# A change to a kernel

A Trainium2 kernel in raw Bass. Each change is traced through the code before it is run; then its result is given, and at the end why.

## The inputs

From the reference program:

~~~python
kernel_name = 'mk_seq_preln_d1_jaxref_r4_96f8ed'
_drawn_inputs = setup_inputs
def setup_inputs(seed: int=0):
    np.random.seed(seed)
    _w = jnp.asarray
    def _L0_attn_setup():
        import jax, jax.numpy as jnp
        import numpy as np
        B, T, D = (2, 512, 256)
        H = 16
        HD = D // H
        WINDOW = 128
        N_GLOBAL = 1
        SCALE = 1.0 / np.sqrt(HD)
        def _attend_mask(T):
            idx = jnp.arange(T)
            dist = jnp.abs(idx[:, None] - idx[None, :])
            attend = dist <= WINDOW
            glb = idx < N_GLOBAL
            attend = attend | glb[:, None] | glb[None, :]
            return attend
        key = jax.random.key(seed)
        ks = jax.random.split(key, 5)
        scale_w = 1.0 / np.sqrt(D)
        return {'x': jax.random.normal(ks[0], (B, T, D), dtype=jnp.float32), 'Wq': jax.random.normal(ks[1], (D, D), dtype=jnp.float32) * scale_w, 'Wk': jax.random.normal(ks[2], (D, D), dtype=jnp.float32) * scale_w, 'Wv': jax.random.normal(ks[3], (D, D), dtype=jnp.float32) * scale_w, 'Wo': jax.random.normal(ks[4], (D, D), dtype=jnp.float32) * scale_w}
    _L0_attn_in = _L0_attn_setup()
    def _L0_ffn_setup():
        import jax, jax.numpy as jnp
        import numpy as np
        def _bitlinear(x, w_latent):
            scale = jax.lax.stop_gradient(jnp.clip(jnp.mean(jnp.abs(w_latent), axis=1, keepdims=True), 1e-05, None))
            tern = jnp.clip(jnp.round(w_latent / scale), -1.0, 1.0)
            w = w_latent + jax.lax.stop_gradient(tern - w_latent)
            return x @ (w * scale).T
        key = jax.random.key(seed)
        ks = jax.random.split(key, 6)
        dim, hidden, rank = (256, 1024, 16)
        B, S = (4, 1024)
        x = jax.random.normal(ks[0], (B, S, dim), dtype=jnp.float32)
        w_fc = 0.02 * jax.random.normal(ks[1], (hidden, dim), dtype=jnp.float32)
        w_proj = 0.02 * jax.random.normal(ks[2], (dim, hidden), dtype=jnp.float32)
        u = 0.02 * jax.random.normal(ks[3], (hidden, rank), dtype=jnp.float32)
        v = 0.02 * jax.random.normal(ks[4], (rank, dim), dtype=jnp.float32)
        fast_b = jax.random.normal(ks[5], (rank, rank), dtype=jnp.float32)
        gate = jnp.float32(0.05)
        return {'x': x, 'fast_b': fast_b, 'w_fc': w_fc, 'w_proj': w_proj, 'u': u, 'v': v, 'gate': gate}
    _L0_ffn_in = _L0_ffn_setup()
    _d = {'L0_attn_x': _L0_attn_in['x'], 'L0_attn_Wq': _L0_attn_in['Wq'], 'L0_attn_Wk': _L0_attn_in['Wk'], 'L0_attn_Wv': _L0_attn_in['Wv'], 'L0_attn_Wo': _L0_attn_in['Wo'], 'L0_ffn_fast_b': _L0_ffn_in['fast_b'], 'L0_ffn_w_fc': _L0_ffn_in['w_fc'], 'L0_ffn_w_proj': _L0_ffn_in['w_proj'], 'L0_ffn_u': _L0_ffn_in['u'], 'L0_ffn_v': _L0_ffn_in['v'], 'L0_ffn_gate': _L0_ffn_in['gate']}
    _x0 = _d['L0_attn_x']
    _d['L0_attn_x'] = jax.random.normal(jax.random.fold_in(jax.random.key(seed), 1), (4, 2048, 256), dtype=_x0.dtype)
    del _x0
    return _d
def setup_inputs(seed=0):
    import zlib
    import numpy as np
    out = dict(_drawn_inputs(seed))
    spreads = {}
    factors = {'L0_ffn_fast_b': 8.0, 'L0_ffn_u': 8.0, 'L0_ffn_v': 8.0}
    for name, (base, spread) in spreads.items():
        noise = np.random.default_rng([zlib.crc32(name.encode()), seed]).standard_normal(out[name].shape)
        drawn = base * np.exp(spread * noise) if base else spread * noise
        out[name] = jnp.asarray(drawn.astype(out[name].dtype))
    for name, factor in factors.items():
        out[name] = (out[name] * factor).astype(out[name].dtype)
    return out
~~~

## The kernel

This version passes the check below. Parts that the changes do not touch are left out, as marked.

~~~python
from contextlib import ExitStack
import numpy as np
import concourse.bass as bass
from concourse import mybir
ACT = mybir.ActivationFunctionType
ALU = mybir.AluOpType
AX = mybir.AxisListType
F32 = mybir.dt.float32
F32R = mybir.dt.float32r
BF16 = mybir.dt.bfloat16
P = 128
B, T, D = 4, 2048, 256
H, HD = 16, 16
# ... lines 14 to 17 left out
KT = D // P
GT = 512
TB = GT // P
G = N // GT
GB = T // GT
VW = HD + 1
VROW = H * VW
# ... lines 25 to 28 left out
DMA = 16
# ... lines 30 to 36 left out
NQ = 4
# ... lines 38 to 45 left out
KROW = T // P * KPITCH
WINDOW = 3 * KPITCH
class Group:
    def __init__(self, g):
        self.g, self.par, self.half = g, g % 2, g // 2
        self.ring, self.turn = g % 4, g // 4
        self.batch, self.of_batch = g // GB, g % GB
# ... lines 53 to 58 left out
def step(body, i):
    body(lambda lag: Group(i - lag) if 0 <= i - lag < G else None)
def identity(pool, tile, sem):
    pool.memset(tile, 1.0).then_inc(sem, 1)
    pool.wait_ge(sem, 1)
    pool.affine_select(out=tile, in_=tile, compare_op=ALU.is_equal, fill=0.0, base=0,
                       pattern=[[-1, P]], channel_multiplier=1).then_inc(sem, 1)
class Norm:
    def __init__(self, nc, ctx, name, outer=None, powers=0):
# ... lines 68 to 81 left out
        self.s_step, self.s_sd, self.s_back, self.s_shift, self.s_scaled, self.s_power = (
            (outer or ctx).enter_context(nc.semaphore(f"{name}_{n}")) for n in ("step", "sd", "back", "shift", "scaled", "power"))
# ... lines 84 to 93 left out
    def spread(self, v, q):
        par, base = q.par, q.g * 3
        v.wait_ge(self.s_step, base + 1)
# ... lines 97 to 99 left out
        v.wait_ge(self.s_step, base + 2)
# ... lines 101 to 104 left out
    def rstd(self, v, q):
        par, base = q.par, q.g * 5
        v.wait_ge(self.s_sd, q.g + 1 - self.powers)
        v.reciprocal(self.r0[:], self.sd[:, par, :]).then_inc(self.s_back, 1)
        v.wait_ge(self.s_back, base + 1)
        v.tensor_tensor(self.t0[:], self.ve[:, par, :], self.r0[:], ALU.mult).then_inc(self.s_back, 1)
        v.wait_ge(self.s_back, base + 2)
        v.tensor_tensor(self.t0[:], self.t0[:], self.r0[:], ALU.mult).then_inc(self.s_back, 1)
        v.wait_ge(self.s_back, base + 3)
        v.tensor_scalar(self.t0[:], self.t0[:], -0.5, 1.5, ALU.mult, ALU.add).then_inc(self.s_back, 1)
        v.wait_ge(self.s_back, base + 4)
# ... lines 116 to 121 left out
    def rstd_power(self, v, q):
        ve = self.ve[:, q.par, :]
        for step, out in enumerate((self.r0[:], self.rs[:, q.par])):
            v.wait_ge(self.s_power, 4 * step + 2)
            v.tensor_tensor(self.t0[:], ve, self.r0[:], ALU.mult).then_inc(self.s_power, 1)
            v.wait_ge(self.s_power, 4 * step + 3)
            v.tensor_tensor(self.t0[:], self.t0[:], self.r0[:], ALU.mult).then_inc(self.s_power, 1)
            v.wait_ge(self.s_power, 4 * step + 4)
            v.tensor_scalar(self.t0[:], self.t0[:], -0.5, 1.5, ALU.mult, ALU.add).then_inc(self.s_power, 1)
            v.wait_ge(self.s_power, 4 * step + 5)
# ... lines 132 to 140 left out
    def root_eps(self, a, q):
        a.wait_ge(self.s_step, q.g * 3 + 3)
        a.activation(self.sd[:, q.par, :], self.mv[:, q.par, :, 1], ACT.Sqrt, bias=self.eps[:, 0:1]
                     ).then_inc(self.s_sd, 1)
    def factor_begin(self, v, q):
        base = q.g * 3
        v.wait_ge(self.s_sd, q.g + 1)
        v.reciprocal(self.r0[:], self.sd[:, q.par, :]).then_inc(self.s_back, 1)
        v.wait_ge(self.s_back, base + 1)
        v.scalar_tensor_tensor(out=self.t0[:], in0=self.mv[:, q.par, :, 1], scalar=EPS, in1=self.r0[:],
                               op0=ALU.add, op1=ALU.mult).then_inc(self.s_back, 1)
    def factor_end(self, v, q):
        base = q.g * 3
        v.wait_ge(self.s_back, base + 2)
        v.scalar_tensor_tensor(out=self.t0[:], in0=self.t0[:], scalar=-0.5, in1=self.r0[:],
                               op0=ALU.mult, op1=ALU.mult).then_inc(self.s_back, 1)
        v.wait_ge(self.s_back, base + 3)
        v.scalar_tensor_tensor(out=self.rs[:, q.par], in0=self.t0[:], scalar=1.5, in1=self.r0[:],
                               op0=ALU.add, op1=ALU.mult).then_inc(self.s_shift, 1)
        v.wait_ge(self.s_shift, q.g * 2 + 1)
        v.scalar_tensor_tensor(out=self.shift[:, q.par], in0=self.mv[:, q.par, :, 0], scalar=-1.0,
                               in1=self.rs[:, q.par], op0=ALU.mult, op1=ALU.mult).then_inc(self.s_shift, 1)
# ... lines 163 to 169 left out
    def scale(self, v, x, xn, q, blocks):
        par = q.par
        v.wait_ge(self.s_back, q.g * 5 + 5)
        for t in blocks:
            ins = v.tensor_scalar(xn[:, t, :], x[:, t, :], self.mv[:, par, t, 0:1], self.rs[:, par, t:t + 1],
                                  ALU.subtract, ALU.mult)
# ... lines 176 to 182 left out
        ins = pe.matmul(out, lhs_lo[k], rhs_hi[k], start=False, stop=(k == n - 1))
    return ins
def block_mask(pool, tile, groups, size, base, sem, value=1.0):
# ... lines 186 to 188 left out
    pool.affine_select(out=tile, in_=tile, compare_op=ALU.is_ge, fill=0.0, base=base,
                       pattern=[[-size, groups]], channel_multiplier=1).then_inc(sem[0], 1)
    pool.wait_ge(sem[0], start + 2)
    pool.affine_select(out=tile, in_=tile, compare_op=ALU.is_ge, fill=0.0, base=size - 1 - base,
                       pattern=[[size, groups]], channel_multiplier=-1).then_inc(sem[0], 1)
    sem[1] = start + 3
def stage_project(nc, x, attn_w, q_dram, k_dram, va_dram, o_dram, weights, sh):
    NB, QR, VS = T // P, 32, VROW + VW
    with ExitStack() as ctx:
        def sb(name, shape, dt=F32):
            return ctx.enter_context(nc.sbuf_tensor(f"p_{name}", shape, dt))
        def sem(name):
            return ctx.enter_context(nc.semaphore(f"p_{name}"))
        xb = sb("x", [P, 4, TB, D])
        xn = sb("xn", [P, 2, TB, D])
        xt_hi = sb("xt_hi", [P, 2, KT, GT], F32R)
        w_in = sb("w_in", [P, 3, KT, D])
        wt_hi = sb("wt_hi", [P, 2, KT, D], F32R)
        wt_lo = sb("wt_lo", [P, 2, KT, D], F32R)
        wv_hi = sb("wv_hi", [P, B, KT, D + H], F32R)
        wv_lo = sb("wv_lo", [P, B, KT, D + H], F32R)
        wq_t = sb("wq_t", [P, KT, D])
# ... lines 211 to 214 left out
        x0_t = sb("x0_t", [P, KT, B])
        head_of = sb("head_of", [P, KT, H])
        q0 = sb("q0", [P, KT, B])
        q0_d = sb("q0_diag", [P, KT, B, H])
# ... lines 219 to 221 left out
        ident = sb("ident", [P, P])
# ... lines 223 to 226 left out
        own = sb("own", [P, H, VW])
        seq_of = sb("seq_of", [P, B])
        m_tok, m_neg, m_diag = sb("m_tok", [P, B * H]), sb("m_neg", [B * H, 1]), sb("m_diag", [B * H, B * H])
        w0 = sb("w0", [P, B, NB, H])
        rden = sb("rden", [P, 1])
        picked = sb("picked", [P, H, VW])
        row, s_row = sh.row, sh.s_row0
        banks = [ctx.enter_context(nc.psum_tensor(f"p_bank{i}", [P, GT], F32)) for i in range(8)]
        t_bank, qk_bank, v_bank = banks[0:2], banks[2:6], banks[6:8]
        w_bank, x0_bank = (banks[2], banks[4], banks[6]), banks[7]
        c_bank = x0_bank[:, P:2 * P]
        turn_bank, over_bank, sum_bank, total_bank = banks[0], banks[1], banks[2], banks[3]
# ... lines 239 to 245 stand in the diff
        s_x = [sem(f"x_in{i}") for i in range(4)]
        s_t, s_hi, s_lo = sem("turned"), sem("xt_hi"), sem("xt_lo")
        s_qk, s_v = sem("qk"), sem("v")
        s_high, s_rest, s_mid, s_low, s_vout = (
            sem("high"), sem("rest"), sem("mid"), sem("low"), sem("v_out"))
        s_gap, s_key0, s_one = sem("gap"), sem("key0"), sem("one")
        s_qout, s_kout, s_vstored = [sem("q_out0"), sem("q_out1")], [sem("k_out0"), sem("k_out1")], sem("v_stored")
        s_mask = sem("mask")
# ... lines 254 to 256 left out
        x_v = x.rearrange("b (g t p) d -> (b g) p t d", t=TB, p=P)
        v_of = va[:].rearrange("p (b n) e -> p b n e", b=B)
        s0_of = v_of[:, :, :, VROW:VROW + H]
        LN, LF, LT, LP = 1, 2, 3, 4
# ... lines 261 to 263 left out
                return q_parts[:, q.par, u, place, :].rearrange("p (n e) -> p n e", e=P)
            return k_parts[:, q.par, u - KT, place, :].rearrange("p (n e) -> p n e", e=KPITCH)[:, :, 1:KPITCH]
        def blocks(bank):
            return bank[:].rearrange("p (n e) -> p n e", e=P)
        block = ctx.enter_context(nc.Block())
# ... lines 269 to 281 stand in the diff
                    sh.load_unit(sp, Unit(0), q_dram, k_dram)
                if q := at(LP):
                    rows = q_dram[bass.ds(q.g, 1)].rearrange("a i d s h m t -> (a i d) s (h m t)")
                    for part, done in ((HIGH, s_high), (MID, s_mid), (LOW, s_low)):
# ... lines 286 to 288 left out
                    rows = k_dram[bass.ds(q.g, 1)].rearrange("a i d s h m t -> (a i d) s (h m t)")
# ... lines 290 to 293 left out
                    sp.dma_start(va_dram[bass.ds(q.g * GT, GT), :].rearrange("(t p) n -> p t n", p=P),
                                 va[:, bass.ds(q.g * TB, TB), 0:VROW]).then_inc(s_vstored, DMA)
# ... lines 296 to 306 left out
        def _(pool):
            identity(pool, ident[:], s_id)
            count = [s_mask, 0]
            for k in range(KT):
                block_mask(pool, head_of[:, k, :], H, HD, k * P, count, QSCALE)
            pool.memset(va[:, :, 0:VROW].rearrange("p n (h e) -> p n h e", e=VW)[:, :, :, HD:VW], 1.0
                        ).then_inc(s_ones, 1)
            block_mask(pool, seq_of[:], B, QR, 0, count)
# ... lines 315 to 332 stand in the diff
                        pool.wait_ge(s_mid, q.g * 4 + u + 1)
                        pool.tensor_tensor(part_of(q, u, LOW), rest[:, u, :].rearrange("p (n e) -> p n e", e=P),
                                           part_of(q, u, MID), ALU.subtract).then_inc(s_low, 1)
                        if u < KT:
# ... lines 337 to 340 left out
                        if q.of_batch == 0:
                            wait(pool, s_gap, (q.g - 1) * KT + m + 1)
                            pool.tensor_tensor(key0[:, m, :], keys[:, :, 0, 1], one[:], ALU.mult).then_inc(s_key0, 1)
                            pool.wait_ge(s_key0, q.batch * KT + m + 1)
# ... lines 345 to 350 stand in the diff
            pool.wait_ge(s_v, G * TB)
            sh.pool_zeros(pool)
# ... lines 353 to 377 stand in the diff
                def turn():
                    if q := at(LT):
                        pe.wait_ge(norm.s_scaled, q.g + 1)
                        for k in range(KT):
                            wait(pe, s_lo, (q.g - 1) * KT + k + 1)
                            for t in range(TB):
                                ins = pe.transpose(t_bank[k][:, t * P:t * P + P],
                                                   xn[:, q.par, t, k * P:k * P + P], ident[:])
# ... lines 386 to 391 left out
                for u in range(2 * KT):
                    if u == KT + 1:
                        turn()
                    if q:
# ... lines 396 to 401 stand in the diff
                if q:
                    if q.g == 0:
# ... lines 404 to 410 stand in the diff
                        three_pass(pe, v_bank[t % 2][:, 0:D + H], [a[:, cut] for a in xh], [a[:, cut] for a in xl],
# ... lines 412 to 423 stand in the diff
            weights.pe_wo(pe)
            pe.wait_ge(s_vout, G * TB)
            weights.pe_w1(pe, 0)
            pe.wait_ge(s_rv, 1)
            pe.transpose(turn_bank[0:B * H, 0:P], m_tok[:], ident[:]).then_inc(s_rpe, 1)
# ... lines 429 to 434 stand in the diff
                    ins = pe.matmul(sum_bank[QR * b:QR * b + H, 0:VROW], w0[:, b, n, :], v_of[:, b, n, 0:VROW],
                                    start=(n == 0), stop=(n == NB - 1))
            ins.then_inc(s_rpe, 1)
            pe.wait_ge(s_rv, 7)
            pe.matmul(total_bank[0:B, 0:VROW], seq_of[:], picked[:].rearrange("p h e -> p (h e)"),
                      start=True, stop=True).then_inc(s_rpe, 1)
        @block.scalar
# ... lines 442 to 450 stand in the diff
                                         w_bank[w][:, k * D:(k + 1) * D].rearrange("p (i h d) -> p i h d", d=HD, h=NQ),
                                         ACT.Copy)
                ins.then_inc(s_whi, 1)
            def body(at):
                q, t, f = at(LP), at(LT), at(LF)
                def high(u):
# ... lines 457 to 459 left out
                    act.activation(part_of(q, u, HIGH), blocks(qk_bank[u]), ACT.Copy,
                                   scale=QSCALE if u < KT else 1.0).then_inc(s_high, 1)
                def mid(u):
                    act.wait_ge(s_rest, q.g * 4 + u + 1)
                    act.activation(part_of(q, u, MID), rest[:, u, :].rearrange("p (n e) -> p n e", e=P), ACT.Copy
                                   ).then_inc(s_mid, 1)
                def v(b):
                    act.wait_ge(s_v, q.g * TB + b + 1)
                    act.activation(va[:, bass.ds(q.g * TB + b, 1), :].rearrange("p a (h e) -> p (a h) e", e=VW)
                                   [:, :, 0:HD],
                                   v_bank[b % 2][:, 0:D + H].rearrange("p (h e) -> p h e", e=HD),
                                   ACT.Copy).then_inc(s_vout, 1)
                if t:
                    wait(act, s_t, (t.g - 2) * KT + KT)
# ... lines 474 to 480 stand in the diff
                if q:
                    high(1)
                if t:
# ... lines 484 to 489 stand in the diff
                        act.wait_ge(s_t, t.g * KT + k + 1)
                        act.activation(xt_hi[:, t.par, k, :], t_bank[k][:], ACT.Copy).then_inc(s_hi, 1)
                if q:
                    mid(0)
                    high(3)
                    if q.g == 0:
                        act.wait_ge(s_ones, 1)
                    v(0)
                    mid(1)
                    v(1)
                    mid(2)
                    v(2)
                    mid(3)
# ... lines 503 to 516 stand in the diff
            weights.act_w1(act, 0)
            weights.act_w1(act, 1)
            act.wait_ge(s_rv, 4)
            act.activation(w0[:].rearrange("p b n h -> p (b n h)"), w0[:].rearrange("p b n h -> p (b n h)"), ACT.Exp
# ... lines 521 to 527 stand in the diff
            dve.wait_ge(s_x0v, 1)
            dve.bn_aggr(x0_mv[:], x0_stats[:]).then_inc(s_x0v, 1)
            dve.wait_ge(s_x0v, 2)
            dve.tensor_scalar(x0_ve[:], x0_mv[:, 1:2], EPS, None, ALU.add).then_inc(s_x0v, 1)
            dve.wait_ge(s_x0sd, 1)
            dve.reciprocal(x0_r0[:], x0_sd[:]).then_inc(s_x0v, 1)
            dve.wait_ge(s_x0v, 4)
            dve.tensor_tensor(x0_t0[:], x0_ve[:], x0_r0[:], ALU.mult).then_inc(s_x0v, 1)
            dve.wait_ge(s_x0v, 5)
            dve.tensor_tensor(x0_t0[:], x0_t0[:], x0_r0[:], ALU.mult).then_inc(s_x0v, 1)
            dve.wait_ge(s_x0v, 6)
            dve.tensor_scalar(x0_t0[:], x0_t0[:], -0.5, 1.5, ALU.mult, ALU.add).then_inc(s_x0v, 1)
            dve.wait_ge(s_x0v, 7)
            dve.tensor_tensor(x0_rs[:], x0_t0[:], x0_r0[:], ALU.mult).then_inc(s_x0v, 1)
# ... lines 542 to 548 stand in the diff
                        w_bank[w][:, k * D:(k + 1) * D].rearrange("p (i h d) -> p i h d", d=HD, h=NQ),
                        wt_hi[:, w, k].bitcast(F32).rearrange("p (i d h) -> p i h d", d=HD, h=NQ), ALU.subtract)
                ins.then_inc(s_wlo, 1)
            def token_maxima(b):
                return dve.tensor_reduce(m_tok[:, b * H:(b + 1) * H], s0_of[:, b].rearrange("p n h -> p h n"), AX.X, ALU.max)
# ... lines 554 to 559 stand in the diff
                    if u < KT:
                        ins = dve.scalar_tensor_tensor(out=rest[:, u, :], in0=qk_bank[u][:], scalar=QSCALE,
                                                       in1=q_parts[:, q.par, u, PLACE[0][HIGH], :],
                                                       op0=ALU.mult, op1=ALU.subtract)
                    else:
                        ins = dve.tensor_tensor(rest[:, u, :].rearrange("p (n e) -> p n e", e=P), blocks(qk_bank[u]),
                                                part_of(q, u, HIGH), ALU.subtract)
# ... lines 567 to 569 left out
                if first:
                    dve.wait_ge(s_x[n.ring], (n.turn + 1) * DMA)
                    norm.blocks(dve, xb[:, n.ring], n, (0,))
                if f:
                    norm.factor_begin(dve, f)
                if q:
                    rest_of(1)
                if f:
# ... lines 578 to 583 stand in the diff
                        dve.tensor_tensor(xt_lo[:, t.par, k, :], t_bank[k][:],
                                          xt_hi[:, t.par, k, :].bitcast(F32), ALU.subtract).then_inc(s_lo, 1)
                if first:
                    norm.blocks(dve, xb[:, n.ring], n, (1,))
                if q:
                    rest_of(3)
                if first:
                    norm.blocks(dve, xb[:, n.ring], n, (2, 3))
                    norm.aggregate(dve, n)
# ... lines 593 to 595 left out
                if q and q.of_batch == 1 and q.batch:
                    dve.wait_ge(s_vout, q.batch * GB * TB)
                    token_maxima(q.batch - 1)
            for i in range(LT):
                step(body, i)
            dve.wait_ge(s_x0pe, 1)
            dve.tensor_copy(x0_t[:].rearrange("p k b -> p (k b)"), x0_bank[:, 0:KT * B]).then_inc(s_x0v, 1)
            w_low(0)
# ... lines 604 to 624 stand in the diff
            for i in range(LP, G + LP):
                step(body, i)
            dve.wait_ge(s_vout, G * TB)
            token_maxima(B - 1).then_inc(s_rv, 1)
            dve.wait_ge(s_rpe, 1)
            dve.tensor_reduce(m_neg[:], turn_bank[0:B * H, 0:P], AX.X, ALU.max, negate=True).then_inc(s_rv, 1)
            dve.wait_ge(s_rv, 2)
            dve.tensor_scalar(m_diag[:], ident[0:B * H, 0:B * H], m_neg[:, 0:1], None, ALU.mult).then_inc(s_rv, 1)
            dve.wait_ge(s_rpe, 2)
            for b in range(B):
                ins = dve.tensor_tensor(w0[:, b], s0_of[:, b],
                                        over_bank[:, b * H:(b + 1) * H].unsqueeze(1).broadcast_to([P, NB, H]), ALU.add)
# ... lines 637 to 641 left out
            dve.wait_ge(s_mask, MASKS)
            dve.reciprocal(rden[:], sum_bank[:, HD:VW]).then_inc(s_rv, 1)
            dve.wait_ge(s_rv, 5)
            dve.scalar_tensor_tensor(out=picked[:].rearrange("p h e -> p (h e)"), in0=sum_bank[:, 0:VROW],
                                     scalar=rden[:, 0:1], in1=own[:].rearrange("p h e -> p (h e)"),
                                     op0=ALU.mult, op1=ALU.mult).then_inc(s_rv, 2)
            dve.wait_ge(s_rpe, 4)
            dve.tensor_copy(row[:], total_bank[0:B, 0:VROW].rearrange("b (h e) -> b h e", h=H)[:, :, 0:HD]
# ... lines 650 to 659 left out
        body(lambda lag, i=i: Unit(i - lag) if 0 <= i - lag < UNITS else None)
# ... lines 661 to 663 left out
HEAD_COLS = 3 * GT
CUT_AHEAD, CUT_BEHIND, CUT_STEP = 0, 2, 3
# ... lines 666 to 669 left out
TURN_OF_M, TURN_OF_S, TURN_BANKS = 2, 5, 3
TURN_OF_TILE = tuple(j + (j >= TURN_OF_M) + (j >= TURN_OF_S - 1) for j in range(TILES))
# ... lines 672 to 681 left out
def in_group(gi, kb):
    return not (gi == 0 and kb == -1) and not (gi == GB - 1 and kb == TB)
class Weights:
    WORDS = 4 * KT * HID // 2 + 2 * KT * D + HID + 2 * KT * P + 2 * D + MH
    def __init__(self, nc, outer, wo, fast_b, w_fc, w_proj, u, v, gate):
        def sem(name):
            return outer.enter_context(nc.semaphore(f"w_{name}"))
# ... lines 689 to 700 left out
        self.s_u, self.s_mag, self.s_fill = sem("u"), sem("mag"), sem("fill")
# ... lines 702 to 705 left out
    def begin(self, nc, ctx, ident, ones, ring):
        def sb(name, shape, dt=F32):
            return ctx.enter_context(nc.sbuf_tensor(f"z_{name}", shape, dt))
        self.nc, self.ident, self.ones, self.ring = nc, ident, ones, ring
# ... lines 710 to 720 left out
        self.ident, self.ring = ident, ring
# ... lines 722 to 787 left out
    def dve_ternary(self, dve, w, half, nhalf, done, n):
# ... lines 789 to 793 left out
        dve.tensor_tensor(self.below[:], w, nhalf.broadcast_to([P, D]), ALU.is_lt).then_inc(self.s_low, 1)
# ... lines 795 to 797 left out
    def dve_low(self, dve):
# ... lines 799 to 812 left out
        dve.tensor_tensor(self.v_t[:, :, 0, 32:32 + RANK], self.v_low[:],
                          self.v_t[:, :, 0, 0:RANK].bitcast(F32), ALU.subtract).then_inc(self.s_lo, 1)
        dve.wait_ge(self.s_pc, 1)
        dve.tensor_tensor(self.wo_lo[:].rearrange("p k n -> p (k n)"), self.ring[0][:],
                          self.wo_hi[:].bitcast(F32).rearrange("p k n -> p (k n)"), ALU.subtract).then_inc(self.s_lo, 1)
# ... lines 818 to 862 left out
    def act_wo(self, act):
        act.wait_ge(self.s_pt, 1)
        act.activation(self.wo_hi[:].rearrange("p k n -> p (k n)"), self.ring[0][:], ACT.Copy).then_inc(self.s_pc, 1)
    def act_w1(self, act, n):
        k, c = n // 2, n % 2 * GT
        act.wait_ge(self.s_pt, 3 + n)
        act.activation(self.w1_t[:, k, c:c + GT], self.ring[(2 + n) % 4][:], ACT.Copy).then_inc(self.s_pc, 1)
    def act_u(self, act, n):
        act.wait_ge(self.s_pt, 7 + n)
        act.activation(self.u_t[:, n * GT:(n + 1) * GT], self.ring[2 + n][:], ACT.Copy).then_inc(self.s_pc, 1)
# ... lines 873 to 877 left out
    def act_mag(self, act):
        act.wait_ge(self.s_pt, 13)
        act.activation(self.mag_row[:], self.ring[0][:], ACT.Copy).then_inc(self.s_pc, 1)
class Shared:
    def __init__(self, nc, outer, ctx, row, band, weights_words):
        def sb(name, shape, dt=F32):
            return ctx.enter_context(nc.sbuf_tensor(f"e_{name}", shape, dt))
        def sem(name):
            return outer.enter_context(nc.semaphore(f"e_{name}"))
        self.nc, self.row, self.band = nc, row, band
        with ExitStack() as place:
            def over(name, shape, dt=F32):
                return place.enter_context(nc.sbuf_tensor(f"f_{name}", shape, dt))
            fill = NQ * KROW // 2 - 4 * TB * D
# ... lines 892 to 913 left out
        self.ident = sb("ident", [P, P])
# ... lines 915 to 932 left out
        self.s_band, self.s_zero, self.s_ones = sem("band"), sem("zero"), [sem(f"ones{q}") for q in range(UPG)]
# ... lines 934 to 951 left out
    def pool_band(self, pool):
# ... lines 953 to 955 left out
        for cols, sign in ((slice(1, KPITCH), 1), (slice(2 * KPITCH + 1, WINDOW), -1)):
            ins = pool.affine_select(out=band[:, cols], in_=band[:, cols], compare_op=ALU.is_ge, fill=NEG,
                                     base=0, pattern=[[sign, P]], channel_multiplier=-sign)
# ... lines 959 to 962 left out
    def ones_filled(self, eng, q):
        eng.memset(self.kt[q][SLOT_ROWS:P].bitcast(F32), TWO_ONES).then_inc(self.s_ones[q], 1)
# ... lines 965 to 970 left out
    def act_sums_read(self, act, u):
# ... lines 972 to 974 left out
        act.activation(self.turned[:, u.upar],
                       self.turn[TURN_OF_S % TURN_BANKS][:].rearrange("p (t h e) -> p t h e", t=TB, h=NQ)
                       [:, :, :, 0:VW], ACT.Copy).then_inc(self.s_s_read, 1)
# ... lines 978 to 980 left out
def stage_attend(nc, outer, block, q_dram, k_dram, va_dram, o_dram, sh, weights, feed):
    with ExitStack() as ctx:
        def sb(name, shape, dt=F32):
            return ctx.enter_context(nc.sbuf_tensor(f"a_{name}", shape, dt))
        def sem(name):
            return outer.enter_context(nc.semaphore(f"a_{name}"))
        kt, qw, ident, sums, turned, p0, t0, den, rden, num, ob = (
# ... lines 988 to 1000 left out
        s_init, s_ident, s_gate0 = sem("init"), sem("ident"), sem("gate0")
        s_zero, s_ones, s_load = sh.s_zero, sh.s_ones, sh.s_load
# ... lines 1003 to 1062 left out
        def _(pool):
# ... lines 1064 to 1066 left out
            pool.affine_select(out=gate0[:], in_=gate0[:], compare_op=ALU.is_gt, fill=0.0, base=-P,
                               pattern=[[0, NQ], [P, TB]], channel_multiplier=1).then_inc(s_gate0, 1)
# ... lines 1069 to 1071 left out
            for q in range(1, UPG):
                pool.wait_ge(s_ones[q], 1)
            def cut(u, half, side):
# ... lines 1075 to 1078 left out
                pool.affine_select(out=blocks, in_=blocks, compare_op=ALU.is_ge, fill=0.0, base=0,
                                   pattern=[[0, NQ // 2 * HEAD_COLS // P // CUT_STEP], [sign, P]],
                                   channel_multiplier=-sign).then_inc(s_cut, 1)
# ... lines 1082 to 1130 left out
        def _(pe):
            def body(at):
# ... lines 1133 to 1169 left out
                def score_bank(n):
# ... lines 1171 to 1173 left out
                    if n == 0:
                        if us.n == 0:
                            pe.wait_ge(s_init, 3)
                        if us.n < UPG:
                            pe.wait_ge(s_ones[us.hq], 1)
# ... lines 1179 to 1242 left out
        def _(act):
            act.wait_ge(s_ident, 2)
            act.activation(kt[0][SLOT_ROWS:P].bitcast(F32).rearrange("p h t -> p (h t)"),
                           ident[SLOT_ROWS:P, 0:1].broadcast_to([P - SLOT_ROWS, NQ * KROW // 2]), ACT.Copy,
                           bias=TWO_ONES, scale=0.0).then_inc(s_ones[0], 1)
# ... lines 1248 to 1253 left out
            def body(at):
                us, um, uo = at(L_SCORE), at(L_SHIFT), at(L_OUT)
                if uo:
                    act.wait_ge(s_sum, uo.n + 1)
                    wait(act, s_s, uo.n - 1)
                    act.activation(sums[:, uo.upar, :], sum_bank[:], ACT.Copy).then_inc(s_sumout, 1)
# ... lines 1260 to 1266 left out
                for c in range(CHUNKS):
# ... lines 1268 to 1275 left out
                    if um and c == 1:
                        act.wait_ge(s_rest, um.n + 1)
                        act.activation(shift[:, um.upar, MID, :], rest[:], ACT.Copy).then_inc(s_mid, 1)
# ... lines 1279 to 1293 left out
        def _(dve):
            dve.wait_ge(sh.s_band, 2)
            def body(at):
                ux, um, uo = at(L_MAX), at(L_SHIFT), at(L_OUT)
                for j in range(TILES):
# ... lines 1299 to 1304 left out
                    if ux:
                        t, h = divmod(j, NQ)
                        start, lo, hi = keys_of(ux.gi, t)
                        bank, c = turn[TURN_OF_TILE[j] % TURN_BANKS], h * TB + t
# ... lines 1309 to 1331 left out
class Feed:
    def __init__(self, nc, ctx, x, o_dram, sh, weights, out):
        def sem(name):
            return ctx.enter_context(nc.semaphore(f"f_{name}"))
        self.sh, self.w = sh, weights
        self.scaled = ctx.enter_context(nc.sbuf_tensor("f_scaled", [P, 2, 2 * D], F32))
        self.norm = Norm(nc, ctx, "n2", powers=1)
# ... lines 1339 to 1341 left out
        self.x_v = x.rearrange("b (g t p) d -> (b g) p t d", t=TB, p=P)
# ... lines 1343 to 1370 left out
    def load_x(self, sp, q):
        if q.g == 0:
            sp.wait_ge(self.sh.s_score, (UNITS - 2) * CHUNKS)
        wait(sp, self.s_out[q.ring], q.turn * DMA)
        sp.dma_start(self.sh.x_rows[:, q.ring], self.x_v[q.g]).then_inc(self.s_xin[q.ring], DMA)
# ... lines 1376 to 1380 left out
    def store(self, sp, q):
        sp.wait_ge(self.s_fin, q.g * KT + KT)
        sp.dma_start(self.out_v[q.g], self.sh.x_rows[:, q.ring]).then_inc(self.s_out[q.ring], DMA)
# ... lines 1384 to 1397 left out
    def pe_turn_norm(self, pe, q):
        pe.wait_ge(self.norm.s_scaled, q.g + 1)
# ... lines 1400 to 1455 left out
    def act_o_high(self, act, q):
        for k in range(KT):
            act.wait_ge(self.s_ot, q.g * KT + k + 1)
            wait(act, self.s_a, (q.g - 1) * 2 + 2)
            act.activation(self.sh.ot_hi[:, k, :], self.t_bank[k][:], ACT.Copy).then_inc(self.s_oth, 1)
    def act_norm_high(self, act, q):
        for k in range(KT):
            act.wait_ge(self.s_xt, q.g * KT + k + 1)
            wait(act, self.s_h, (q.g - 2) * MH + MH)
            act.activation(self.sh.xt_hi[:, q.par, k, :], self.t_bank[k][:], ACT.Copy).then_inc(self.s_hi, 1)
    def act_z_high(self, act, q):
        act.wait_ge(self.s_z, q.g + 1)
        wait(act, self.s_h, q.g * MH)
        act.activation(self.sh.zs[:], self.t_bank[0][:], ACT.Copy).then_inc(self.s_zhi, 1)
# ... lines 1470 to 1487 left out
    def dve_o_low(self, dve, q):
        for k in range(KT):
            dve.wait_ge(self.s_oth, q.g * KT + k + 1)
            dve.tensor_tensor(self.sh.ot_lo[:, k, :], self.t_bank[k][:], self.sh.ot_hi[:, k, :].bitcast(F32),
                              ALU.subtract).then_inc(self.s_otc, 1)
    def dve_x1(self, dve, q):
        dve.wait_ge(self.s_xin[q.ring], (q.turn + 1) * DMA)
# ... lines 1495 to 1504 left out
    def dve_norm_low(self, dve, q):
        for k in range(KT):
            dve.wait_ge(self.s_hi, q.g * KT + k + 1)
            dve.tensor_tensor(self.sh.xt_lo[:, q.par, k, :], self.t_bank[k][:],
                              self.sh.xt_hi[:, q.par, k, :].bitcast(F32), ALU.subtract).then_inc(self.s_lo, 1)
# ... lines 1510 to 1529 left out
def stage_feed(block, feed):
    sh, norm = feed.sh, feed.norm
    LX, LF, LB = 1, 2, 3
# ... lines 1533 to 1667 left out
~~~

## The check

Each version is built for the chip and then run in the instruction-level simulator with its race detector on. The run must end, and the outputs must be finite and agree with the reference within bounds. A version can fail by a data race, a semaphore race, a deadlock, NaN or inf, wrong values, a read of memory that it has not written, or a refusal by the build. The simulator fills memory that was never written with NaN and refuses most reads of bytes that still belong to an earlier tile.

## Change 1, to the kernel above

~~~diff
--- before.py
+++ after.py
@@ -239,7 +239,7 @@
         norm = Norm(nc, ctx, "n1")
         ones = sb("ones", [P, P])
         weights.begin(nc, ctx, ident, ones, (qk_bank[2], qk_bank[3], v_bank[0], v_bank[1]))
-        s_w, s_id, s_ones = sem("weights_in"), sem("ident"), sem("ones")
+        s_w, s_id, s_ones, s_tile1 = [sem(f"weights_in{w}") for w in range(3)], sem("ident"), sem("ones"), sem("ones_tile")
         s_wt, s_whi, s_wlo, s_wv = sem("w_turned"), sem("w_hi"), sem("w_lo"), sem("wv_copies")
         s_x0, s_x0v, s_x0sd, s_x0pe = sem("x0_in"), sem("x0_vector"), sem("x0_sd"), sem("x0_tensor")
         s_chi, s_clo = sem("c_hi"), sem("c_lo")
@@ -269,13 +269,21 @@
         @block.sync
         def _(sp):
             sp.dma_start(x0[:], x[:, 0:1, :].rearrange("b a d -> (b a) d")).then_inc(s_x0, DMA)
-            for w in range(3):
-                sp.dma_start(w_in[:, w], attn_w[w].rearrange("(m p) k -> p m k", p=P)).then_inc(s_w, DMA)
+            def load_x(q):
+                sp.dma_start(xb[:, q.ring], x_v[bass.ds(q.g, 1)].rearrange("a p t d -> (a p) t d")
+                             ).then_inc(s_x[q.ring], DMA)
+            def load_w(w):
+                sp.dma_start(w_in[:, w], attn_w[w].rearrange("(m p) k -> p m k", p=P)).then_inc(s_w[w], DMA)
+            load_x(Group(0))
+            load_w(0)
+            load_w(1)
+            load_x(Group(1))
+            load_w(2)
             def body(at):
                 if q := at(0):
                     wait(sp, norm.s_scaled, q.g - 4 + 1)
-                    sp.dma_start(xb[:, q.ring], x_v[bass.ds(q.g, 1)].rearrange("a p t d -> (a p) t d")
-                                 ).then_inc(s_x[q.ring], DMA)
+                    if q.g >= 2:
+                        load_x(q)
                     weights.load(sp, q.g)
                 if (q := at(LP)) and q.g == G - 2:
                     sp.wait_ge(s_t, G * KT)
@@ -315,18 +323,18 @@
             weights.pool_fill(pool)
             pool.memset(one[:], 1.0).then_inc(s_one, 1)
             pool.wait_ge(s_one, 1)
-            pool.memset(own[:], 0.0).then_inc(s_mask, 1)
-            pool.wait_ge(s_mask, count[1] + 1)
-            for b in range(B):
-                pool.affine_select(out=own[:], in_=own[:], compare_op=ALU.not_equal, fill=1.0, base=-QR * b,
-                                   pattern=[[-1, H], [0, VW]], channel_multiplier=1).then_inc(s_mask, 1)
-                pool.wait_ge(s_mask, count[1] + 2 + b)
-            pool.wait_ge(s_whi, 4)
-            pool.tensor_copy(wv_hi[:, 1:B, :, 0:D], wv_hi[:, 0:1, :, 0:D].broadcast_to([P, B - 1, KT, D])
-                             ).then_inc(s_wv, 1)
-            pool.wait_ge(s_wlo, 3)
-            pool.tensor_copy(wv_lo[:, 1:B, :, 0:D], wv_lo[:, 0:1, :, 0:D].broadcast_to([P, B - 1, KT, D])
-                             ).then_inc(s_wv, 1)
+            def own_mask():
+                pool.memset(own[:], 0.0).then_inc(s_mask, 1)
+                pool.wait_ge(s_mask, count[1] + 1)
+                for b in range(B):
+                    pool.affine_select(out=own[:], in_=own[:], compare_op=ALU.not_equal, fill=1.0, base=-QR * b,
+                                       pattern=[[-1, H], [0, VW]], channel_multiplier=1).then_inc(s_mask, 1)
+                    pool.wait_ge(s_mask, count[1] + 2 + b)
+            def wv_copies(b):
+                pool.wait_ge(s_whi, 4)
+                pool.tensor_copy(wv_hi[:, b, :, 0:D], wv_hi[:, 0, :, 0:D]).then_inc(s_wv, 1)
+                pool.wait_ge(s_wlo, 3)
+                pool.tensor_copy(wv_lo[:, b, :, 0:D], wv_lo[:, 0, :, 0:D]).then_inc(s_wv, 1)
             def body(at):
                 if q := at(LP):
                     for u in range(2 * KT):
@@ -345,6 +353,10 @@
                         pool.tensor_tensor(keys[:, :, :, 0], key0[:, m, :].unsqueeze(2).broadcast_to([P, PARTS, TB]),
                                            one[:].unsqueeze(2).broadcast_to([P, PARTS, TB]), ALU.mult
                                            ).then_inc(s_gap, 1)
+                    if 1 <= q.g < B:
+                        wv_copies(q.g)
+                    if q.g == GB:
+                        own_mask()
             sweep(body, LP)
             sh.pool_band(pool)
             pool.wait_ge(sh.s_band, 2)
@@ -353,25 +365,41 @@
             pool.wait_ge(sh.s_zero, Q_BUFS)
         @block.tensor
         def _(pe):
-            pe.wait_ge(s_id, 2)
-            for w in range(3):
-                pe.wait_ge(s_w, 3 * DMA)
+            def turn_w(w):
+                pe.wait_ge(s_w[w], DMA)
                 for k in range(KT):
                     for m in range(KT):
                         ins = pe.transpose(w_bank[w][:, k * D + m * P:k * D + m * P + P],
                                            w_in[:, w, m, k * P:k * P + P], ident[:])
                 ins.then_inc(s_wt, 1)
+            def idle_products(bank, count):
+                for n in range(count):
+                    pe.matmul(bank[:, 0:P], ones[:], ones[:], start=True, stop=True)
+            def first_queries():
+                pe.wait_ge(s_x0v, 10)
+                pe.wait_ge(s_whi, 2)
+                for m in range(KT):
+                    for k in range(KT):
+                        ins = pe.matmul(x0_bank[:, (KT + m) * B:(KT + m + 1) * B], wq_t[:, k, m * P:m * P + P],
+                                        x0_t[:, k, :], start=(k == 0), stop=(k == KT - 1))
+                ins.then_inc(s_x0pe, 1)
+            def key_factors():
+                pe.wait_ge(s_x0v, 12)
+                for k in range(KT):
+                    for m in range(KT):
+                        ins = pe.matmul(c_bank[:, k * B * H:(k + 1) * B * H], w_in[:, 1, m, k * P:k * P + P],
+                                        q0_d[:, m].rearrange("p b h -> p (b h)"), start=(m == 0), stop=(m == KT - 1))
+                ins.then_inc(s_x0pe, 1)
+            pe.wait_ge(s_tile1, 1)
+            idle_products(qk_bank[3], 10)
+            pe.wait_ge(s_id, 2)
             pe.wait_ge(s_x0v, 9)
             for k in range(KT):
                 ins = pe.transpose(x0_bank[:, k * B:(k + 1) * B], x0n[:, k * P:k * P + P], ident[0:B, 0:B])
             ins.then_inc(s_x0pe, 1)
-            pe.wait_ge(s_x0v, 10)
-            pe.wait_ge(s_whi, 1)
-            for m in range(KT):
-                for k in range(KT):
-                    ins = pe.matmul(x0_bank[:, (KT + m) * B:(KT + m + 1) * B], wq_t[:, k, m * P:m * P + P],
-                                    x0_t[:, k, :], start=(k == 0), stop=(k == KT - 1))
-            ins.then_inc(s_x0pe, 1)
+            turn_w(0)
+            turn_w(1)
+            idle_products(qk_bank[3], 8)
             def wv(tile, q):
                 return [tile[:, bass.ds(q.batch, 1), k, :].rearrange("p a n -> p (a n)") for k in range(KT)]
             def body(at):
@@ -396,6 +424,10 @@
                         w, m = u // KT, (u % KT) * P
                         if q.g == 0 and u % KT == 0:
                             pe.wait_ge(s_wlo, w + 1)
+                        if q.g == 0 and u == 1:
+                            turn_w(2)
+                        if q.g == 0 and u == 2:
+                            key_factors()
                         wait(pe, s_rest, (q.g - 1) * 4 + u + 1)
                         three_pass(pe, qk_bank[u][:], [wt_hi[:, w, k, m:m + P] for k in range(KT)],
                                    [wt_lo[:, w, k, m:m + P] for k in range(KT)], xh, xl).then_inc(s_qk, 1)
@@ -404,7 +436,7 @@
                         pe.wait_ge(s_wlo, 3)
                         pe.wait_ge(s_clo, 1)
                     if q.g == GB:
-                        pe.wait_ge(s_wv, 2)
+                        pe.wait_ge(s_wv, 2 * (B - 1))
                     for t in range(TB):
                         wait(pe, s_vout, q.g * TB + t - 1)
                         cut = slice(t * P, (t + 1) * P)
@@ -412,12 +444,7 @@
                                    wv(wv_hi, q), wv(wv_lo, q)).then_inc(s_v, 1)
             for i in range(LP):
                 step(body, i)
-            pe.wait_ge(s_x0v, 12)
-            for k in range(KT):
-                for m in range(KT):
-                    ins = pe.matmul(c_bank[:, k * B * H:(k + 1) * B * H], w_in[:, 1, m, k * P:k * P + P],
-                                    q0_d[:, m].rearrange("p b h -> p (b h)"), start=(m == 0), stop=(m == KT - 1))
-            ins.then_inc(s_x0pe, 1)
+            first_queries()
             for i in range(LP, G + LP):
                 step(body, i)
             pe.wait_ge(s_rest, G * 2 * KT)
@@ -429,6 +456,7 @@
             weights.pe_w1(pe, 1)
             pe.wait_ge(s_rv, 3)
             pe.matmul(over_bank[:, 0:B * H], ones[0:B * H, :], m_diag[:], start=True, stop=True).then_inc(s_rpe, 1)
+            idle_products(total_bank, 10)
             pe.wait_ge(s_rexp, 1)
             for n in range(NB):
                 for b in range(B):
@@ -442,9 +470,7 @@
         def _(act):
             act.wait_ge(s_x0v, 3)
             act.activation(x0_sd[:], x0_ve[:], ACT.Sqrt).then_inc(s_x0sd, 1)
-            act.wait_ge(s_wt, 1)
-            act.activation(wq_t[:].rearrange("p k n -> p (k n)"), w_bank[0][:], ACT.Copy).then_inc(s_whi, 1)
-            for w in range(2):
+            def w_high(w):
                 act.wait_ge(s_wt, w + 1)
                 for k in range(KT):
                     ins = act.activation(wt_hi[:, w, k].rearrange("p (i d h) -> p i h d", d=HD, h=NQ),
@@ -474,7 +500,7 @@
                     norm.scale_act(act, xb[:, t.ring], xn[:, t.par], t, (0, 1))
                 if q:
                     high(0)
-                if f:
+                if f and f.g != 1:
                     norm.root_eps(act, f)
                 if t:
                     norm.scale_act(act, xb[:, t.ring], xn[:, t.par], t, (2,))
@@ -484,6 +510,14 @@
                     norm.scale_act(act, xb[:, t.ring], xn[:, t.par], t, (3,))
                 if q:
                     high(2)
+                if q and q.g == 0:
+                    act.wait_ge(s_x0pe, 3)
+                    act.activation(wv_hi[:, :, :, D:D + H],
+                                   c_bank[:, 0:KT * B * H].rearrange("p (k b h) -> p b k h", k=KT, b=B), ACT.Copy
+                                   ).then_inc(s_chi, 1)
+                if t and t.g == 0:
+                    act.wait_ge(s_wlo, 1)
+                    act.activation(wq_t[:].rearrange("p k n -> p (k n)"), w_bank[0][:], ACT.Copy).then_inc(s_whi, 1)
                 if t:
                     wait(act, s_v, (t.g - 2) * TB + TB)
                     for k in range(KT):
@@ -503,14 +537,13 @@
                     v(3)
             for i in range(LT):
                 step(body, i)
+            w_high(0)
+            step(body, LT)
+            w_high(1)
+            norm.root_eps(act, Group(1))
             act.wait_ge(s_wt, 3)
             act.activation(wv_hi[:, 0, :, 0:D], w_bank[2][:].rearrange("p (k n) -> p k n", k=KT), ACT.Copy
                            ).then_inc(s_whi, 1)
-            step(body, LT)
-            act.wait_ge(s_x0pe, 3)
-            act.activation(wv_hi[:, :, :, D:D + H],
-                           c_bank[:, 0:KT * B * H].rearrange("p (k b h) -> p b k h", k=KT, b=B), ACT.Copy
-                           ).then_inc(s_chi, 1)
             for i in range(LP, G + LP):
                 step(body, i)
             weights.act_wo(act)
@@ -521,7 +554,7 @@
                            ).then_inc(s_rexp, 1)
         @block.vector
         def _(dve):
-            dve.memset(ones[:], 1.0)
+            dve.memset(ones[:], 1.0).then_inc(s_tile1, 1)
             dve.memset(norm.eps[:], EPS)
             dve.wait_ge(s_x0, DMA)
             dve.bn_stats(x0_stats[:], x0[:]).then_inc(s_x0v, 1)
@@ -542,7 +575,7 @@
             dve.wait_ge(s_x0v, 8)
             dve.tensor_scalar(x0n[:], x0[:], x0_mv[:, 0:1], x0_rs[:], ALU.subtract, ALU.mult).then_inc(s_x0v, 1)
             def w_low(w):
-                dve.wait_ge(s_whi, w + 2)
+                dve.wait_ge(s_whi, (1, 3)[w])
                 for k in range(KT):
                     ins = dve.tensor_tensor(
                         wt_lo[:, w, k].rearrange("p (i d h) -> p i h d", d=HD, h=NQ),
@@ -554,6 +587,8 @@
             def body(at):
                 q, t, f, n = at(LP), at(LT), at(LF), at(LN)
                 first = n if n and n.g not in (1, 2) else None
+                if f and f.g == 1:
+                    f = None
                 def rest_of(u):
                     dve.wait_ge(s_high, q.g * 4 + u + 1)
                     wait(dve, s_low, (q.g - 1) * 4 + u + 1)
@@ -578,6 +613,11 @@
                     norm.factor_end(dve, f)
                 if q:
                     rest_of(2)
+                if q and q.g == 0:
+                    dve.wait_ge(s_chi, 1)
+                    dve.tensor_tensor(wv_lo[:, :, :, D:D + H],
+                                      c_bank[:, 0:KT * B * H].rearrange("p (k b h) -> p b k h", k=KT, b=B),
+                                      wv_hi[:, :, :, D:D + H].bitcast(F32), ALU.subtract).then_inc(s_clo, 1)
                 if t:
                     for k in range(KT):
                         dve.wait_ge(s_hi, t.g * KT + k + 1)
@@ -604,21 +644,19 @@
             dve.wait_ge(s_x[1], DMA)
             norm.blocks(dve, xb[:, 1], Group(1), range(TB))
             norm.aggregate(dve, Group(1))
+            step(body, LT)
             dve.wait_ge(s_x0pe, 2)
             dve.tensor_copy(q0[:].rearrange("p k b -> p (k b)"), x0_bank[:, KT * B:2 * KT * B]).then_inc(s_x0v, 1)
             dve.wait_ge(s_x0v, 11)
             dve.wait_ge(s_mask, 3 * KT)
             dve.tensor_tensor(q0_d[:], head_of[:].unsqueeze(2).broadcast_to([P, KT, B, H]),
                               q0[:].unsqueeze(3).broadcast_to([P, KT, B, H]), ALU.mult).then_inc(s_x0v, 1)
-            step(body, LT)
             w_low(1)
+            norm.factor_begin(dve, Group(1))
+            norm.factor_end(dve, Group(1))
             dve.wait_ge(s_whi, 4)
             dve.tensor_tensor(wv_lo[:, 0, :, 0:D], w_bank[2][:].rearrange("p (k n) -> p k n", k=KT),
                               wv_hi[:, 0, :, 0:D].bitcast(F32), ALU.subtract).then_inc(s_wlo, 1)
-            dve.wait_ge(s_chi, 1)
-            dve.tensor_tensor(wv_lo[:, :, :, D:D + H],
-                              c_bank[:, 0:KT * B * H].rearrange("p (k b h) -> p b k h", k=KT, b=B),
-                              wv_hi[:, :, :, D:D + H].bitcast(F32), ALU.subtract).then_inc(s_clo, 1)
             dve.wait_ge(s_x[2], DMA)
             norm.blocks(dve, xb[:, 2], Group(2), range(TB))
             norm.aggregate(dve, Group(2))
~~~

### Trace

1. Hunks in order.
- Semaphores: `s_w` becomes three, one per weight; new `s_tile1`.
- SP: x0, x(0), w0, w1, x(1), w2 are queued first; the body loads x only for g >= 2.
- Pool: `own_mask` moves to q.g == GB; the V copies become per batch, at q.g 1..3, on `s_wv`.
- PE head: idle products in `qk_bank[3]` (bank 5); x0 transposes before `turn_w(0)` and `turn_w(1)`; `first_queries` and `key_factors` are now functions.
- PE body: `turn_w(2)` at g 0, u 1; `key_factors` at g 0, u 2; the `s_wv` wait becomes 2*(B-1).
- PE after the first LP steps: `first_queries()`. PE tail: idle products in `total_bank` (bank 3).
- ACT: `w_high(0)` before step LT, `wq_t` inside it, then `w_high(1)`, `root_eps(Group(1))` and `wv_hi`; the c copy moves into step 4.
- DVE: `s_tile1` increment; `w_low` waits (1, 3); factor of group 1 moved; q0 after step LT; c low part in step 4.

2. Loads. `load_x(Group(0))` and `load_x(Group(1))` use rings 0 and 1, whose first waits are for 16. The body repeats neither, because of `if q.g >= 2`. The old wait for these groups had a target of at most -1. Each `s_w[w]` gets one DMA of 16 and `turn_w` waits for DMA, so no wait mixes two transfers. Closed.

3. Bank map: t_bank 0,1; qk_bank 2..5; v_bank 6,7; w_bank 2,4,6; x0_bank and c_bank 7. The weights ring is 4,5,6,7.

4. Count of `s_whi`, by ACT alone: `w_high(0)` gives 1, `wq_t` in step 3 gives 2, `w_high(1)` gives 3, `wv_hi` gives 4. Waiters: `w_low(0)` needs 1, `first_queries` needs 2, `w_low(1)` needs 3, and the wv_lo subtract and Pool need 4. Each number names its producer. `s_wlo` is 1 for `w_low(0)`, 2 for `w_low(1)`, 3 for wv_lo. This agrees with PE's `w + 1` and 3.

5. Can step 3 lock up? PE passes `s_tile1`, `s_id` 2 and `s_x0v` 9; the last needs ACT's `x0_sd`, which is first on ACT. PE then does turns 0 and 1 and enters the body; step 3 turns group 0 after `s_scaled` 1. ACT runs steps 0..2 (`root_eps` of group 0 at step 2), then `w_high(0)` on `s_wt` 1, then step 3. Its scaling needs group 0's factor, which DVE makes at step 2. ACT's `s_wlo` 1 wait needs DVE's `w_low(0)`, which follows DVE's step 2, `s_x0pe` 1 and `s_whi` 1. All are already produced. No loop so far.

6. Continuation. DVE takes group 1's statistics, then step 3 with `f` set to None, waiting on `s_hi` from ACT, which waits on PE's turn. PE ends step 3 and runs `first_queries` (`s_x0v` 10, `s_whi` 2), giving `s_x0pe` 2. DVE copies q0 (11) and q0_d (12). `s_mask` 3*KT is 6, from two masks of three increments each. Then `w_low(1)` needs `s_whi` 3; ACT gives it after `s_wt` 2. `factor_begin(Group(1))` needs `s_sd` 2: ACT's `root_eps(Group(1))` needs `s_step` 6, already given by `aggregate`. DVE then waits for `s_whi` 4, ACT for `s_wt` 3.

7. `s_wt` 3 comes from PE at g 0, u 1. To get there PE needs `s_wlo` 1 and the split group 0; the lines that fetch xh and xl are left out, but both halves were produced in step 3. Product 0 has no earlier `s_rest` target. So `turn_w(2)` runs and ACT and DVE go on. At u 2 PE needs `s_wlo` 2 and `s_x0v` 12, both ahead of DVE's `s_whi` 4 wait. At u 3 `turn()` needs `s_scaled` 2: ACT scales group 1 blocks 0..3 before `high(2)`, around `high(0)` and `high(1)`, and those need only products 0 and 1. No cycle.

8. Does product 0 overwrite bank 2 while it is still being read? Readers are `w_high(0)`, `w_low(0)` and `wq_t`. PE holds `s_wlo` 1 and, through `first_queries`, `s_whi` 2. ACT's wait on `s_wlo` 1 also separates its `wq_t` read from DVE's read of the same bank, which matters because the Trainium skill's PSUM page says two engines collide even when both read one bank and quadrant. Closed by `act.wait_ge(s_wlo, 1)`.

9. Bank 4: product 2 waits for `s_wlo` 2, after ACT's read (`s_whi` 3) and DVE's. Bank 6: `turn_w(2)` writes it, ACT reads, DVE reads after 4, and the first V product waits for `s_wlo` 3. Closed.

10. Bank 7. PE transposes x0, DVE copies (`s_x0v` 10), PE `first_queries`, DVE q0 (11, then 12), PE `key_factors`, ACT on `s_x0pe` 3, DVE on `s_chi` 1, PE V products on `s_clo` 1. That is a strict chain. Each start/stop pair finishes before the next start, so clearing the bank's bits spoils no open sum. In step 4 ACT reaches the c copy after `high(2)`, whose product follows `key_factors`. DVE reaches `s_chi` after `rest_of(2)`, which needs only `high(2)`. ACT's `mid(0)` comes later and needs rest 0. No cycle.

11. Idle products. `ones` is written by the DVE memset that increments `s_tile1`, so the read is ordered. Bank 5 has no reader until product 3, which starts fresh on the same engine; the skill's PSUM page says matmuls start and complete in program order. At the tail, bank 3 was `qk_bank[1]`; PE has waited for `s_rest` G*2*KT, and each rest follows the high copy. The ring does not include bank 3. The total product starts fresh and DVE reads it on `s_rpe` 4; idle products do not increment `s_rpe`. Operands are 128 by 128 fp32 into 128 columns, within a bank. Closed.

12. Moved factor of group 1. `s_back` bases are 3 for group 1 and 6 for group 2; group 2's factor runs in step 4, so order stays 0, 1, 2. `s_sd` is 1, 2, 3 likewise: ACT skips f.g == 1 at step 3 and `root_eps(Group(1))` precedes step 4. Does group 3's statistics write mv[1] while ACT reads it? It comes at DVE step 4, after DVE waited for `s_sd` 2 and, for scaling, uses the same slot only through mean and variance already folded into rs and shift. The body of `scale_act` is left out; were it to read mv, DVE's `xt_lo` wait on `s_hi` for group 1 precedes `blocks(..., (2, 3))` and `aggregate`. Closed.

13. Pool copies. Batch b is written at q.g = b, two increments each; 3 batches give 6 = 2*(B-1), and PE waits for 6 at q.g 4. Pool's group 3 depends on ACT, DVE and the stores of groups up to 3, not on PE's group 4 V products. Columns 0:D and ACT's or DVE's D:D+H are disjoint. The copy operands are SBUF only, legal for Pool.

14. `own_mask` keeps 1 + B increments after `count[1]`, with waits `count[1] + 1` to `count[1] + 5`; the DVE read of `own` waits for MASKS at the end. The total is unchanged. The semaphore count grows by three; the full total cannot be formed from the printed lines.

15. Weighing. No fault was found. The riskiest new access is the `wq_t` read of bank 2 placed beside DVE's read and PE's first product; `act.wait_ge(s_wlo, 1)` and `pe.wait_ge(s_whi, 2)` close it. The next riskiest is the crossed waits of step 4, which resolve in the order of steps 6 and 7. The forecast is a pass.

Verdict before the run: it passes the check (chance of passing: 88 in 100).

### Result

The version passed the check.

## Why change 1 passed

A near version failed with a data race:

~~~text
PsumBankConflict: PSUM bank conflict (core 0): Activation READ(p_bank2) and the earlier DVE READ(p_bank2) both use PSUM bank 2, partitions 0-31, and nothing orders them: the earlier instruction is DVE instruction #27 and engine Activation is only synchronized with DVE instructions through #24.
Prior Instruction I-2555 : DVE TensorTensor out=[dt.float32r@p_wt_lo_set+256:[[1024, 128], [64, 4], [1, 4], [4, 16]]] in=[dt.float32@p_bank2_set+256:[[512, 128], [1, 256]], dt.float32@p_wt_hi_set+256:[[1024, 128], [64, 4], [1, 4], [4, 16]]] op=AluOpType.subtract  update:S[p_w_lo]++1
[cut]
~~~

From that version to this one:

~~~diff
--- before.py
+++ after.py
@@ -517,4 +517,5 @@
                                    ).then_inc(s_chi, 1)
                 if t and t.g == 0:
+                    act.wait_ge(s_wlo, 1)
                     act.activation(wq_t[:].rearrange("p k n -> p (k n)"), w_bank[0][:], ACT.Copy).then_inc(s_whi, 1)
                 if t:
~~~

The change moves an ACT read of bank 2, the `wq_t` copy of `w_bank[0][:]`, behind the two reads of `w_high(0)`. DVE's `w_low(0)` now waits only for `s_whi` 1, so its two subtracts read bank 2 while ACT may reach that copy. `act.wait_ge(s_wlo, 1)` orders them: the last subtract carries the `s_wlo` increment.

The near version lacks exactly that line. Its message names the pair: an Activation READ of `p_bank2` and DVE #27, a subtract into `p_wt_lo_set+256` that increments `p_w_lo`; Activation was synchronized with DVE only through #24. This is the k = 1 subtract of `w_low(0)`.

The kernel before the change made the `wq_t` copy first, and `w_low(0)` waited for `s_whi` 2, after that copy and the two `wt_hi` reads of bank 2.

The deciding rule is on the PSUM page and in the message: two engines may not use one bank and quadrant at once, two reads included. The page measured ScalarE and VectorE reads colliding with error 1004 and mostly wrong data; this near version was not run on a chip.

The added wait closes no cycle: `w_low(0)` needs `s_x0pe` 1 and `s_whi` 1, both produced before ACT reaches step 3. PE's product 0 overwrites bank 2 only after `first_queries` passes `s_whi` 2.

The trace in hindsight. Step 8 decided it: it named the two reads of bank 2 and the wait between them, which the near version's message confirms. Recounted: `s_whi` runs 1, 2, 3, 4; Pool makes 2 * 3 = 6 `s_wv` increments; `own_mask` makes five on `s_mask`; three semaphores are added. Step 7 rested on left-out lines for `xh` and `xl`, step 12 on the left-out body of `scale_act`, step 14 on a semaphore total that cannot be formed. The pass settles, for the simulator, the crossed waits of step 7, the reuse of `mv` in step 12 and the build's semaphore supply in step 14. It says nothing about the chip.

To carry over. When a copy out of a PSUM bank is moved past the point that lets another engine read that bank, check for a wait between the two reads, since on trn2 reads by ScalarE and VectorE of one bank and quadrant also collide.
